# Splitting k's summed squares into two float32r parts through q's shared buffers, with the tensor queue's filler work reordered around it

A Trainium2 kernel in raw Bass, reviewed for correctness before it was run.

## The reference

~~~python
import numpy as np
import jax
import jax.numpy as jnp
def _softmax(x, axis=-1):
    return jax.nn.softmax(x, axis=axis)
def _gelu(x):
    return jax.nn.gelu(x, approximate=True)
def _silu(x):
    return jax.nn.silu(x)
def _sigmoid(x):
    return jax.nn.sigmoid(x)
def _layernorm(x, axis=-1, eps=1e-05):
    m = jnp.mean(x, axis=axis, keepdims=True)
    v = jnp.var(x, axis=axis, keepdims=True)
    return (x - m) / jnp.sqrt(v + eps)
def _scatter_add(tgt, idx, src, axis=0):
    return tgt.at[idx].add(src)
def _segment_sum(src, seg, n):
    return jax.ops.segment_sum(src, seg, n)
kernel_name = 'mk_seq_preln_d1_jaxref_r8_18ed53'
def setup_inputs(seed: int=0):
    np.random.seed(seed)
    _w = jnp.asarray
    def _L0_attn_setup():
        import jax, jax.numpy as jnp
        import numpy as np
        import math
        D_MODEL = 128
        NUM_HEADS = 16
        key = jax.random.key(seed)
        k1, k2, k3 = jax.random.split(key, 3)
        B, S = (2, 256)
        x = jax.random.normal(k1, (B, S, D_MODEL), dtype=jnp.float32)
        W_kqv = jax.random.normal(k2, (D_MODEL, 3 * D_MODEL), dtype=jnp.float32) * (1.0 / math.sqrt(D_MODEL))
        m = jax.random.normal(k3, (NUM_HEADS, 1, 1), dtype=jnp.float32)
        return {'x': x, 'W_kqv': W_kqv, 'm': m}
    _L0_attn_in = _L0_attn_setup()
    def _L0_ffn_setup():
        import jax, jax.numpy as jnp
        import numpy as np
        DIM = 128
        DEPTH = 6
        HEADS = 16
        DIM_HEAD = 64
        WINDOW = 32
        INNER = HEADS * DIM_HEAD
        DIM_INNER = int(DIM * 4 * 2 / 3)
        QK_SCALE = 8.0
        def shift_tokens(t):
            a, s = jnp.split(t, 2, -1)
            s = jnp.pad(s, ((0, 0), (1, 0), (0, 0)))[:, :-1]
            return jnp.concatenate([a, s], -1)
        def l2norm(t):
            return t / jnp.maximum(jnp.linalg.norm(t, axis=-1, keepdims=True), 1e-12)
        def rotate_half(x):
            x1, x2 = jnp.split(x, 2, -1)
            return jnp.concatenate([-x2, x1], -1)
        def rotary_tables(n):
            half = jnp.arange(0, DIM_HEAD, 2, dtype=jnp.float32)
            inv_freq = 1.0 / 10000.0 ** (half / DIM_HEAD)
            t = jnp.arange(n, dtype=jnp.float32)
            freqs = t[:, None] * inv_freq[None, :]
            freqs = jnp.concatenate([freqs, freqs], -1)
            base_scale = (half + 0.4 * DIM_HEAD) / (1.4 * DIM_HEAD)
            power = (t - n // 2) / (WINDOW // 2)
            scale = base_scale[None, :] ** power[:, None]
            scale = jnp.concatenate([scale, scale], -1)
            return (freqs, scale)
        def local_attention(q, k, v):
            b, h, n, d = q.shape
            w = WINDOW
            nw = n // w
            bq = q.reshape(b, h, nw, w, d)
            bk = k.reshape(b, h, nw, w, d)
            bv = v.reshape(b, h, nw, w, d)
            def look(t):
                p = jnp.pad(t, ((0, 0), (0, 0), (1, 0), (0, 0), (0, 0)))
                return jnp.concatenate([p[:, :, :nw], p[:, :, 1:]], axis=3)
            bk2, bv2 = (look(bk), look(bv))
            seq = jnp.arange(n).reshape(nw, w)
            seq_p = jnp.pad(seq, ((1, 0), (0, 0)), constant_values=-1)
            jt = jnp.concatenate([seq_p[:nw], seq_p[1:]], axis=1)
            it = seq[:, :, None]
            jb = jt[:, None, :]
            mask = (it < jb) | (it > jb + w) | (jb == -1)
            sim = jnp.einsum('bhwie,bhwje->bhwij', bq, bk2) * QK_SCALE
            sim = jnp.where(mask, -jnp.finfo(sim.dtype).max, sim)
            attn = jax.nn.softmax(sim, -1)
            out = jnp.einsum('bhwij,bhwje->bhwie', attn, bv2)
            return out.reshape(b, h, n, d)
        def attn_layer(x, Wqkv, qs, ksc, Wo):
            b, n, _ = x.shape
            qkv = x @ Wqkv
            q, k, v = jnp.split(qkv, 3, -1)
            sh = lambda t: t.reshape(b, n, HEADS, DIM_HEAD).transpose(0, 2, 1, 3)
            q, k, v = (sh(q), sh(k), sh(v))
            q = l2norm(q) * qs
            k = l2norm(k) * ksc
            freqs, scale = rotary_tables(n)
            cos, sin = (jnp.cos(freqs), jnp.sin(freqs))
            q = q * cos * scale + rotate_half(q) * sin * scale
            inv = 1.0 / scale
            k = k * cos * inv + rotate_half(k) * sin * inv
            out = local_attention(q, k, v)
            out = out.transpose(0, 2, 1, 3).reshape(b, n, INNER)
            return out @ Wo
        def ffn_layer(x, g, bln, W1, b1, W2, b2):
            mu = x.mean(-1, keepdims=True)
            var = ((x - mu) ** 2).mean(-1, keepdims=True)
            xn = (x - mu) / jnp.sqrt(var + 1e-05) * g + bln
            hg = xn @ W1 + b1
            a, gate = jnp.split(hg, 2, -1)
            return a * jax.nn.gelu(gate, approximate=False) @ W2 + b2
        key = jax.random.key(seed)
        ks = jax.random.split(key, 8)
        B, N = (2, 256)
        init = lambda k, shape: jax.random.normal(k, shape, jnp.float32) * 0.02
        return {'x': jax.random.normal(ks[0], (B, N, DIM), jnp.float32), 'Wqkv': init(ks[1], (DEPTH, DIM, 3 * INNER)), 'q_scale': jnp.ones((DEPTH, DIM_HEAD), jnp.float32), 'k_scale': jnp.ones((DEPTH, DIM_HEAD), jnp.float32), 'Wo': init(ks[2], (DEPTH, INNER, DIM)), 'ln_g': jnp.ones((DEPTH, DIM), jnp.float32), 'ln_b': jnp.zeros((DEPTH, DIM), jnp.float32), 'W1': init(ks[3], (DEPTH, DIM, 2 * DIM_INNER)), 'b1': jnp.zeros((DEPTH, 2 * DIM_INNER), jnp.float32), 'W2': init(ks[4], (DEPTH, DIM_INNER, DIM)), 'b2': jnp.zeros((DEPTH, DIM), jnp.float32)}
    _L0_ffn_in = _L0_ffn_setup()
    _d = {'L0_attn_x': _L0_attn_in['x'], 'L0_attn_W_kqv': _L0_attn_in['W_kqv'], 'L0_attn_m': _L0_attn_in['m'], 'L0_ffn_Wqkv': _L0_ffn_in['Wqkv'], 'L0_ffn_q_scale': _L0_ffn_in['q_scale'], 'L0_ffn_k_scale': _L0_ffn_in['k_scale'], 'L0_ffn_Wo': _L0_ffn_in['Wo'], 'L0_ffn_ln_g': _L0_ffn_in['ln_g'], 'L0_ffn_ln_b': _L0_ffn_in['ln_b'], 'L0_ffn_W1': _L0_ffn_in['W1'], 'L0_ffn_b1': _L0_ffn_in['b1'], 'L0_ffn_W2': _L0_ffn_in['W2'], 'L0_ffn_b2': _L0_ffn_in['b2']}
    _x0 = _d['L0_attn_x']
    _d['L0_attn_x'] = jax.random.normal(jax.random.fold_in(jax.random.key(seed), 1), (4, 512, 128), dtype=_x0.dtype)
    del _x0
    return _d
def reference(L0_attn_x, L0_attn_W_kqv, L0_attn_m, L0_ffn_Wqkv, L0_ffn_q_scale, L0_ffn_k_scale, L0_ffn_Wo, L0_ffn_ln_g, L0_ffn_ln_b, L0_ffn_W1, L0_ffn_b1, L0_ffn_W2, L0_ffn_b2):
    def _L0_attn_ref(x, W_kqv, m):
        import jax, jax.numpy as jnp
        import numpy as np
        import math
        D_MODEL = 128
        NUM_HEADS = 16
        B, S, D = x.shape
        H = NUM_HEADS
        hd = D // H
        scale = math.sqrt(D)
        kqv = x @ W_kqv
        k, q, v = jnp.split(kqv, 3, axis=-1)
        q = q.reshape(B, S, H, hd)
        k = k.reshape(B, S, H, hd)
        v = v.reshape(B, S, H, hd)
        rel = (jnp.arange(S)[None, :] - jnp.arange(S)[:, None]).astype(x.dtype)
        bias = m[None, :, :, :] * rel[None, None, :, :]
        score = jnp.einsum('bqhd,bkhd->bhqk', q, k) / scale + bias
        causal = jnp.tril(jnp.ones((S, S), dtype=bool))
        score = jnp.where(causal[None, None, :, :], score, -jnp.inf)
        attn = jax.nn.softmax(score, axis=-1)
        out = jnp.einsum('bhqk,bkhd->bqhd', attn, v).reshape(B, S, D)
        return out
    def _L0_ffn_ref(x, Wqkv, q_scale, k_scale, Wo, ln_g, ln_b, W1, b1, W2, b2):
        import jax, jax.numpy as jnp
        import numpy as np
        DIM = 128
        DEPTH = 6
        HEADS = 16
        DIM_HEAD = 64
        WINDOW = 32
        INNER = HEADS * DIM_HEAD
        DIM_INNER = int(DIM * 4 * 2 / 3)
        QK_SCALE = 8.0
        def shift_tokens(t):
            a, s = jnp.split(t, 2, -1)
            s = jnp.pad(s, ((0, 0), (1, 0), (0, 0)))[:, :-1]
            return jnp.concatenate([a, s], -1)
        def l2norm(t):
            return t / jnp.maximum(jnp.linalg.norm(t, axis=-1, keepdims=True), 1e-12)
        def rotate_half(x):
            x1, x2 = jnp.split(x, 2, -1)
            return jnp.concatenate([-x2, x1], -1)
        def rotary_tables(n):
            half = jnp.arange(0, DIM_HEAD, 2, dtype=jnp.float32)
            inv_freq = 1.0 / 10000.0 ** (half / DIM_HEAD)
            t = jnp.arange(n, dtype=jnp.float32)
            freqs = t[:, None] * inv_freq[None, :]
            freqs = jnp.concatenate([freqs, freqs], -1)
            base_scale = (half + 0.4 * DIM_HEAD) / (1.4 * DIM_HEAD)
            power = (t - n // 2) / (WINDOW // 2)
            scale = base_scale[None, :] ** power[:, None]
            scale = jnp.concatenate([scale, scale], -1)
            return (freqs, scale)
        def local_attention(q, k, v):
            b, h, n, d = q.shape
            w = WINDOW
            nw = n // w
            bq = q.reshape(b, h, nw, w, d)
            bk = k.reshape(b, h, nw, w, d)
            bv = v.reshape(b, h, nw, w, d)
            def look(t):
                p = jnp.pad(t, ((0, 0), (0, 0), (1, 0), (0, 0), (0, 0)))
                return jnp.concatenate([p[:, :, :nw], p[:, :, 1:]], axis=3)
            bk2, bv2 = (look(bk), look(bv))
            seq = jnp.arange(n).reshape(nw, w)
            seq_p = jnp.pad(seq, ((1, 0), (0, 0)), constant_values=-1)
            jt = jnp.concatenate([seq_p[:nw], seq_p[1:]], axis=1)
            it = seq[:, :, None]
            jb = jt[:, None, :]
            mask = (it < jb) | (it > jb + w) | (jb == -1)
            sim = jnp.einsum('bhwie,bhwje->bhwij', bq, bk2) * QK_SCALE
            sim = jnp.where(mask, -jnp.finfo(sim.dtype).max, sim)
            attn = jax.nn.softmax(sim, -1)
            out = jnp.einsum('bhwij,bhwje->bhwie', attn, bv2)
            return out.reshape(b, h, n, d)
        def attn_layer(x, Wqkv, qs, ksc, Wo):
            b, n, _ = x.shape
            qkv = x @ Wqkv
            q, k, v = jnp.split(qkv, 3, -1)
            sh = lambda t: t.reshape(b, n, HEADS, DIM_HEAD).transpose(0, 2, 1, 3)
            q, k, v = (sh(q), sh(k), sh(v))
            q = l2norm(q) * qs
            k = l2norm(k) * ksc
            freqs, scale = rotary_tables(n)
            cos, sin = (jnp.cos(freqs), jnp.sin(freqs))
            q = q * cos * scale + rotate_half(q) * sin * scale
            inv = 1.0 / scale
            k = k * cos * inv + rotate_half(k) * sin * inv
            out = local_attention(q, k, v)
            out = out.transpose(0, 2, 1, 3).reshape(b, n, INNER)
            return out @ Wo
        def ffn_layer(x, g, bln, W1, b1, W2, b2):
            mu = x.mean(-1, keepdims=True)
            var = ((x - mu) ** 2).mean(-1, keepdims=True)
            xn = (x - mu) / jnp.sqrt(var + 1e-05) * g + bln
            hg = xn @ W1 + b1
            a, gate = jnp.split(hg, 2, -1)
            return a * jax.nn.gelu(gate, approximate=False) @ W2 + b2
        for i in range(DEPTH):
            x = attn_layer(shift_tokens(x), Wqkv[i], q_scale[i], k_scale[i], Wo[i]) + x
            x = ffn_layer(shift_tokens(x), ln_g[i], ln_b[i], W1[i], b1[i], W2[i], b2[i]) + x
        return x
    x = L0_attn_x
    x = x + _L0_attn_ref(_layernorm(x, axis=-1), L0_attn_W_kqv, L0_attn_m)
    x = x + _L0_ffn_ref(_layernorm(x, axis=-1), L0_ffn_Wqkv, L0_ffn_q_scale, L0_ffn_k_scale, L0_ffn_Wo, L0_ffn_ln_g, L0_ffn_ln_b, L0_ffn_W1, L0_ffn_b1, L0_ffn_W2, L0_ffn_b2)
    return x
_drawn_inputs = setup_inputs
def setup_inputs(seed=0):
    import zlib
    import numpy as np
    out = dict(_drawn_inputs(seed))
    spreads = {'L0_ffn_q_scale': (1.0, 0.6),
     'L0_ffn_k_scale': (1.0, 0.6),
     'L0_ffn_ln_g': (1.0, 0.6),
     'L0_ffn_ln_b': (0.0, 0.8),
     'L0_ffn_b1': (0.0, 0.8),
     'L0_ffn_b2': (0.0, 0.1)}
    factors = {'L0_ffn_W1': 3.916, 'L0_ffn_W2': 3.829}
    for name, (base, spread) in spreads.items():
        noise = np.random.default_rng([zlib.crc32(name.encode()), seed]).standard_normal(out[name].shape)
        drawn = base * np.exp(spread * noise) if base else spread * noise
        out[name] = jnp.asarray(drawn.astype(out[name].dtype))
    for name, factor in factors.items():
        out[name] = (out[name] * factor).astype(out[name].dtype)
    return out
~~~

## The kernel before

This version passed the check below.

Parts that the change does not touch are left out, as marked.

~~~python
from contextlib import ExitStack
import numpy as np
import concourse.bass as bass
from concourse import mybir
F32 = mybir.dt.float32
F32R = mybir.dt.float32r
BF16 = mybir.dt.bfloat16
ALU = mybir.AluOpType
ACT = mybir.ActivationFunctionType
AX_X = mybir.AxisListType.X
P = 128
SEQS, TOK, D = 4, 512, 128
CHUNKS = TOK // P
HEADS = 16
GLOBAL_DIM = D // HEADS
GROUP = 4
SLOT = P // GROUP
MAX_ROW = 3 * GLOBAL_DIM + 4
GROUPS = SEQS * GROUP
STEPS = 2 * CHUNKS
DEPTH = 6
DIM_HEAD = 64
INNER = HEADS * DIM_HEAD
PAIRS = INNER // P
WINDOW = 32
QK_SCALE = 8.0
HALF_P = P // 2
REACH = HALF_P + WINDOW
NEAR = CHUNKS * REACH
TILES = 2 * CHUNKS
GPB = HEADS // GROUP
HALF_HEAD = DIM_HEAD // 2
FFN = int(D * 4 * 2 / 3)
FFN_TILES = [(j * P, min(P, FFN - j * P)) for j in range(-(-FFN // P))]
NF = len(FFN_TILES)
BODIES = DEPTH * SEQS
LN_EPS = 1e-5
MASKED = -1e30
NORM_SHIFT = 20
NORM_CAP = 1e12
LN_EXP = "natural_log_exp_and_others"
V_HALF = CHUNKS
Q_PARTS = 3
V_W = 2
EXTRA = {(2, 0): 79, (2, 1): 1, (3, 0): 1, (3, 1): 1, (4, 0): 1, (4, 1): 1, (5, 0): 1, (5, 1): 1, (6, 0): 1, (6, 1): 1, (7, 0): 1, (7, 1): 1, (8, 0): 1, (8, 1): 1, (9, 0): 1, (9, 1): 1, (10, 0): 1, (10, 1): 1, (11, 0): 1, (11, 1): 1, (12, 0): 1, (12, 1): 1, (13, 0): 1, (13, 1): 1, (14, 0): 1, (14, 1): 1, (15, 0): 1, (15, 1): 1}
def rotary_constants():
    half = np.arange(0, DIM_HEAD, 2, dtype=np.float32)
    inv_freq = (1.0 / np.float32(10000.0) ** (half / DIM_HEAD)).astype(np.float32)
    t = np.arange(TOK, dtype=np.float32)
    freqs = t[:, None] * inv_freq[None, :]
    freqs = np.concatenate([freqs, freqs], -1)
    base = ((half + np.float32(0.4 * DIM_HEAD)) / np.float32(1.4 * DIM_HEAD)).astype(np.float32)
    power = ((t - TOK // 2) / np.float32(WINDOW // 2)).astype(np.float32)
    scale = base[None, :] ** power[:, None]
    scale = np.concatenate([scale, scale], -1).astype(np.float32)
    inv = np.float32(1.0) / scale
    tables = [np.cos(freqs) * scale * np.float32(QK_SCALE), np.sin(freqs) * scale * np.float32(QK_SCALE),
              np.cos(freqs) * inv, np.sin(freqs) * inv]
    return np.stack([np.tile(x[:, 0:HALF_HEAD].T, (GROUP, 1)) for x in tables], 1).astype(np.float32)
def shape_constants():
# ... lines 61 to 65 left out
    near = np.tile(np.where(seen, 0.0, MASKED), (1, CHUNKS))
    first = near.copy()
    first[:, 0:WINDOW] = MASKED
    def by_rows(a):
        return np.tile(a.reshape(2, WINDOW, -1).transpose(1, 0, 2).reshape(WINDOW, -1), (GROUP, 1))
    masks = np.concatenate([by_rows(np.eye(HALF_P)), by_rows(first), by_rows(near), np.eye(P)], 1).astype(np.float32)
    strips = [np.tile(a.reshape(GROUP, SLOT, P).transpose(1, 0, 2).reshape(SLOT, -1), (GROUP, 1))
# ... lines 73 to 95 left out
LOW_Q, LOW_K, SIGN_Q, SIGN_K, M_HI_Q, M_LO_Q, M_HI_K, M_LO_K, C_EPS, C_TINY, C_SHIFT, C_ZERO = range(12)
def build_program(nc, x, w_kqv, m, w_qkv, q_scale, k_scale, w_o, ln_g, ln_b, w_1, b_1, w_2, b_2,
                  rotary, masks, blocks, wide, out):
    with ExitStack() as ctx:
        def sb(name, shape, dt=F32):
            return ctx.enter_context(nc.sbuf_tensor(name, shape, dt))
        def sem(name):
            return ctx.enter_context(nc.semaphore(name))
        ring = [ctx.enter_context(nc.psum_tensor(f"ring{i}", [P, 2, 512], F32)) for i in range(4)]
# ... lines 105 to 228 left out
        a_s2 = sem("g_scores_by_key")
        a_exp = sem("g_exp_ready")
        a_o = sem("g_attended_global")
        a_og = sem("g_group_out")
        a_ot = sem("g_group_turned")
        a_inv = sem("g_sums_inverted")
        a_oe = sem("g_heads_normed")
        a_x1 = sem("g_x_residual")
        a_yt = sem("g_y_turned")
        a_state = sem("g_state_ready")
        s_xin = sem("x_in_loaded")
        s_xs = sem("xs_ready")
        s_xhi = sem("xs_hi_written")
        s_p = [sem("q_proj"), sem("k_proj")]
        s_sq = [sem("q_squared"), sem("k_squared")]
        s_ss = [sem("q_squares_summed_and_parted"), sem("k_squares_summed")]
        s_lt = [sem("q_layer_tables"), sem("k_layer_tables")]
        s_tab = [sem("q_times_tables"), sem("k_times_tables")]
        s_rot = [sem("q_rotated"), sem("k_rotated")]
        s_n2 = [sem("q_norm2"), sem("k_norm2")]
        s_ln = [sem("q_ln"), sem("k_ln")]
        s_r = [sem("q_rnorm"), sem("k_rnorm")]
        s_fin = [sem("q_final"), sem("k_final")]
        s_v = sem("v_proj")
        s_ve = sem("v_out")
        s_s = sem("scores_for_max")
        s_mx = sem("max_ready")
        s_tm = sem("max_turned")
        s_nm = sem("max_row_ready")
        s_st = sem("turned_scores")
        s_e = sem("probs_ready")
# ... lines 260 to 287 left out
        O_BANK, TURN_BANK = bank[6], bank[7]
# ... lines 289 to 296 left out
        RING = ring_order()
        PLACE = {step: at for at, step in enumerate(RING)}
# ... lines 299 to 310 left out
        TURNS = turn_order()
        NORMS = [x for x in TURNS if x[0] in "xy"]
# ... lines 313 to 316 left out
        def _(sp):
# ... lines 318 to 349 left out
            def load_input(g, s, ready=None):
# ... lines 351 to 356 left out
                sp.dma_start(x_in[HALF_P:P, 1:TOK], state[HALF_P:P, s * TOK:(s + 1) * TOK - 1]).then_inc(s_xin, 16)
            def body(g, s, l_rest=None, l_w2=None, l_next=None, first=False, last=False):
                if l_rest is not None:
                    sp.wait_ge(f_x, g - 1)
# ... lines 361 to 397 left out
            load_input(0, 0, 1)
            def layer(l, first=False, last=False):
                body(SEQS * l, 0, l_rest=None if first else l, first=first)
                body(SEQS * l + 1, 1, l_w2=None if first else l, first=first)
# ... lines 402 to 413 left out
        PARAM_LOADS = 1 + 4 * GROUP + 3 + 2 * NF
        CONST_LOADS = 4 + 4
        @block.gpsimd
        def _(pool):
# ... lines 418 to 438 left out
            def sum_squares(n, i):
                pool.wait_ge(s_sq[i], n + 1)
                if not (isinstance(n, int) and n == 0):
                    pool.wait_ge(s_n2[i], n)
                pool.tensor_tensor(sq_sum[:, i, :], sq[:, i, 0, :], sq[:, i, 1, :], ALU.add).then_inc(s_ss[i], 1)
            def rotate(n, i, x):
                pool.wait_ge(s_tab[i], n + 1)
# ... lines 446 to 455 left out
            HALF = D // 2
# ... lines 457 to 465 left out
            def split_w1(l):
# ... lines 467 to 472 left out
                pool.wait_ge(p_w1, l + 1)
                pool.tensor_tensor(w1_lo[:], w1_raw[:], w1_hi[:].bitcast(F32), ALU.subtract).then_inc(s_w1s, 1)
            def body(g, age=2, l_next=None, last=False):
                for grp in range(GPB):
                    n = GPB * g + grp
# ... lines 478 to 503 left out
            rotary(0)
            def layer(l, first=False, last=False):
                body(SEQS * l, age=0 if first else 2)
                body(SEQS * l + 1, age=1 if first else 2)
# ... lines 508 to 516 left out
        def _(pe):
            def three(dst, lhs, rhs, stop=True):
                (lh, ll), (rh, rl) = lhs, rhs
                pe.matmul(dst, lh, rh, start=True, stop=False)
# ... lines 521 to 550 left out
            def project_group(g, k):
# ... lines 552 to 558 left out
                pe.matmul(TURN_BANK[:], (wq_pad, wk_pad)[k][:, grp * P:(grp + 1) * P], xn_t[s % 2][:],
                          start=True, stop=True).then_inc(a_proj, 1)
            def scores_by_query(g, i):
                c, pair = divmod(i, 2)
# ... lines 563 to 691 left out
            def max_banks_free(n, g, grp, age):
                if not (isinstance(n, int) and n == 0):
                    pe.wait_ge(s_lns, n)
                if grp == 1:
# ... lines 696 to 699 left out
                if grp == 2 and age > 1:
                    pe.wait_ge(f_he, NF * g - NF - 1)
            def keys_banks_free(n, g, grp, age, nxt):
                if grp == 0:
                    pe.wait_ge(s_ve, V_HALF * (2 * g + 1) + 1)
                if grp == 1:
                    pe.wait_ge(s_ve, V_HALF * (2 * g + 1) + 3)
                if grp == 2 and age > 1:
                    pe.wait_ge(f_he, NF * g - NF)
                if grp == 3 and nxt:
                    pe.wait_ge(s_ve, V_HALF * (2 * g + 2) + 2)
            def project(n, g, grp, i, parts=(0, 1)):
                if i == 0:
                    pe.wait_ge(s_w, PAIRS * (g // SEQS) + 2 * grp + 2)
                    if grp == 0:
                        pe.wait_ge(s_xs, g + 1)
                for x in parts:
                    mm = three(ring[2 + i][:, x, :], (wqk_hi[:, i, grp, x, :], wqk_lo[:, i, grp, x, :]), (xs_hi, xs_lo))
                if 1 in parts:
                    mm.then_inc(s_p[i], 1)
            def norm2_q(n):
                pe.wait_ge(s_tab[0], n + 1)
                pe.wait_ge(s_ss[0], Q_PARTS * n + 3)
                pe.matmul(bank[4], ones_r[:], ss_hi[:], start=True, stop=False)
                pe.matmul(bank[4], ones_r[:], ss_lo[:], start=False, stop=True).then_inc(s_n2[0], 1)
            def norm2_k(n):
                pe.wait_ge(s_tab[1], n + 1)
                pe.wait_ge(s_ss[1], n + 1)
                pe.matmul(bank[6], head_ones, sq_sum[:, 1, :], start=True, stop=True).then_inc(s_n2[1], 1)
            def value_tile(g, half_, c, b):
                if c == 0:
                    pe.wait_ge(s_w, PAIRS * (g // SEQS) + PAIRS // 2 * (half_ + 1))
                at = slice(half_ * INNER // 2, (half_ + 1) * INNER // 2)
                lhs = (xs_hi[:, c * P:(c + 1) * P], xs_lo[:, c * P:(c + 1) * P])
                three(bank[b], lhs, (wv_hi[:, at], wv_lo[:, at])).then_inc(s_v, 1)
            def upper_half(ap):
                return ap.bitcast(BF16)[:, 1::2]
            def max_scores(n):
                pe.wait_ge(s_fin[0], n + 1)
                pe.wait_ge(s_fin[1], n + 1)
                for b in range(2):
                    for e in range(2):
                        for r in range(GROUP):
                            pe.matmul(max_bank[r][half(e), 0:NEAR], eye_half[head_rows(r), b, :],
                                      (near_first, near_mask)[e][head_rows(r), b, :], start=(b == 0), stop=False)
                for c in range(CHUNKS):
                    for x in range(2):
                        for e in range(2):
                            for r in range(GROUP):
                                at = HALF_P * (2 * c + e)
                                mm = pe.matmul(max_bank[r][half(e), c * REACH:(c + 1) * REACH],
                                               upper_half(q_fin[head_rows(r), x, at:at + HALF_P]),
                                               upper_half(k_fin[head_rows(r), x, at:at + REACH]), start=False,
                                               stop=(c == CHUNKS - 1 and x == 1))
                mm.then_inc(s_s, 1)
            def turn_max(n):
                pe.wait_ge(s_mx, 2 * n + 2)
                for c in range(CHUNKS):
                    mm = pe.matmul(bank[7][:, c * P:(c + 1) * P], neg_max[:, c, :], eye16, start=True, stop=True)
                mm.then_inc(s_tm, 1)
            def turned_scores(n, chunks):
                if chunks[0] == 0:
                    for b in range(2):
                        for e in range(2):
                            for r in range(GROUP):
                                pe.matmul(bank[r][half(e), 0:NEAR], eye_half[head_rows(r), b, :],
                                          near_mask[head_rows(r), b, :], start=(b == 0), stop=False)
                for c in chunks:
                    for x in range(2):
# ... lines 769 to 783 left out
            def attend_part(grp, x, e, dst, fresh):
                for i in range(CHUNKS):
# ... lines 786 to 788 left out
                    for r in range(GROUP):
# ... lines 790 to 792 left out
                        yield (dst[head_rows(r), at:at + q], w, probs_t[half(e), r, i * REACH:i * REACH + q],
                               fresh and i == 0)
            def attend(n, g, grp, phase):
                if phase == 0:
                    pe.wait_ge(s_const, 16 * CONST_LOADS)
# ... lines 798 to 822 left out
            def mean(f):
                pe.wait_ge(f_sh, f + 1)
                pe.matmul(bank[5], mean_w, x_sh[:], start=True, stop=True).then_inc(f_mean, 1)
            def var(f):
                pe.wait_ge(f_sq, f + 1)
                pe.matmul(bank[5], mean_w, sq_f[:], start=True, stop=True).then_inc(f_var, 1)
            def up(f, i):
                l = f // SEQS
                at, n = FFN_TILES[i % NF]
# ... lines 832 to 847 left out
            def body(g, age=2, last=False):
                f, old = g - 1, g - 2
                for grp in range(GPB):
                    n = GPB * g + grp
                    nxt = not (last and grp == GPB - 1)
                    gn, grp_n = (g, grp + 1) if grp + 1 < GPB else (g + 1, 0)
                    max_banks_free(n, g, grp, age)
                    max_scores(n)
                    if nxt:
                        q_bank_free(n + 1, g, grp, age)
                        project(n + 1, gn, grp_n, 0)
# ... lines 859 to 863 left out
                    if grp == 2 and age > 1:
                        up(old, 5)
                    if grp == 3 and nxt:
                        value_tile(g + 1, 0, 1, 6)
                    turn_max(n)
                    if not (isinstance(n, int) and n == 0):
                        pe.wait_ge(s_nrm, n)
                    turned_scores(n, (0, 1))
                    if nxt:
                        keys_banks_free(n, g, grp, age, nxt)
                        project(n + 1, gn, grp_n, 1, parts=(0,))
                        pe.wait_ge(s_nm, n + 1)
                        project(n + 1, gn, grp_n, 1, parts=(1,))
                    turned_scores(n, (2, 3))
                    take_maxima(n)
                    if nxt:
                        pe.wait_ge(s_tab[0], n + 2)
                    if grp == 0 and age > 1:
                        up(old, 0)
                    if grp == 1 and age > 0:
                        mean(f)
                    if grp == 2 and age > 0:
                        var(f)
                    if grp == 3 and nxt:
                        value_tile(g + 1, 0, 2, 5)
                    if nxt:
                        norm2_q(n + 1)
                    attend(n, g, grp, 0)
                    if grp == 0 and age > 1:
                        up(old, 1)
                    if nxt:
                        norm2_k(n + 1)
                    if grp == 0 and age > 0:
                        out_proj(f, 1, 0)
                    if grp == 1 and age > 1:
                        up(old, 3)
                    attend(n, g, grp, 1)
                    if grp == 0:
                        if age > 1:
                            pe.wait_ge(s_ln[0], n + 2)
                            up(old, 2)
                        if age > 0:
                            out_proj(f, 1, 1)
                    if grp == 1 and age > 1:
                        up(old, 4)
                    if grp == 2 and age > 1:
                        pe.wait_ge(f_ln, g)
                        down(old, range(NF))
                    if grp == 3 and nxt:
                        pe.wait_ge(s_ln[0], n + 2)
                        value_tile(g + 1, 0, 3, 4)
                    attend(n, g, grp, 2)
                    if grp == 0:
                        if age > 1:
# ... lines 918 to 926 left out
                    if grp == 3:
                        if nxt:
                            pe.wait_ge(s_ve, V_HALF * (2 * g + 2) + 3)
                        else:
# ... lines 931 to 935 left out
            norm2_q(0)
            norm2_k(0)
            pe.wait_ge(s_tab[0], 1)
            pe.wait_ge(s_ln[0], 1)
# ... lines 940 to 983 left out
        def _(act):
# ... lines 985 to 990 left out
            def turned_x_out(s):
                act.wait_ge(a_xt, s + 1)
                act.activation(xn_t[s % 2][:], TURN_BANK[:], ACT.Copy).then_inc(a_xte, 1)
            def state_out(s):
                act.wait_ge(a_yt, s + 1)
                act.activation(state[:, s * TOK:(s + 1) * TOK], TURN_BANK[:], ACT.Copy).then_inc(a_state, 1)
            def values_out(s):
                act.wait_ge(a_v, s + 1)
# ... lines 999 to 1019 left out
            def group_out(g):
                act.wait_ge(a_o, CHUNKS * (g + 1))
                if g > 0:
                    act.wait_ge(a_ot, g)
                act.activation(o_group[:], O_BANK[:], ACT.Copy).then_inc(a_og, 1)
            act.preload_act_table_set(LN_EXP)
            act.wait_ge(s_const, 16 * CONST_LOADS)
# ... lines 1027 to 1054 left out
                if grp == 0 and s + 1 < SEQS:
                    rstd_of("x", s + 1)
                if grp == 1 and s > 0:
                    rstd_of("y", s - 1)
            state_out(SEQS - 1)
            def layer_tables(l, i):
                if not (isinstance(l, int) and l == 0):
                    act.wait_ge(s_tab[i], GPB * SEQS * l)
                for part, x, factor in ((0, 0, 0), (0, 1, 1), (1, 0, 0), (1, 1, 2)):
                    one = act.activation(tabs[:, i, part, x, :], rot_sb[:, 2 * i + part, :], ACT.Identity,
                                         scale=scales[:, i, factor, bass.ds(l, 1)])
                one.then_inc(s_lt[i], 1)
            def square(n, i):
                act.wait_ge(s_p[i], n + 1)
                if not (isinstance(n, int) and n == 0):
                    act.wait_ge(s_ss[i], Q_PARTS * n if i == 0 else n)
                act.activation(sq[:, i, :, :], ring[2 + i][:], ACT.Square).then_inc(s_sq[i], 1)
            def upper_part(n):
                act.wait_ge(s_ss[0], Q_PARTS * n + 1)
                act.activation(ss_hi[:], sq_sum[:, 0, :], ACT.Copy).then_inc(s_ss[0], 1)
            def rnorm(n, i):
                act.wait_ge(s_n2[i], n + 1)
                if not (isinstance(n, int) and n == 0):
                    act.wait_ge(s_fin[i], n)
                act.activation(r_norm[:, i, :], bank[4 + 2 * i], ACT.Ln, bias=const(C_TINY),
                               scale=float(2 ** NORM_SHIFT)).then_inc(s_ln[i], 1)
                act.wait_ge(s_ln[i], n + 1)
                act.activation(r_norm[:, i, :], r_norm[:, i, :], ACT.Exp, bias=const(C_SHIFT), scale=-0.5
                               ).then_inc(s_r[i], 1)
            def value_out(g, half_, c, b):
                if c == 0 and half_ == 1 and not (isinstance(g, int) and g == 0):
                    act.wait_ge(s_o, GPB * g)
                if c == 0 and half_ == 0 and not (isinstance(g, int) and g == 0):
                    act.wait_ge(s_o, GPB * g - GPB // 2)
                act.wait_ge(s_v, V_HALF * (2 * g + half_) + c + 1)
                act.activation(v_sb[:, c, half_ * INNER // 2:(half_ + 1) * INNER // 2], bank[b], ACT.Copy
                               ).then_inc(s_ve, 1)
            def max_row(n):
                act.wait_ge(s_tm, n + 1)
                if not (isinstance(n, int) and n == 0):
                    act.wait_ge(s_st, n)
                act.activation(neg_row[:, 0:TOK], bank[7], ACT.Copy).then_inc(s_nm, 1)
            def exps(n):
                act.wait_ge(s_st, n + 1)
                if not (isinstance(n, int) and n == 0):
                    act.wait_ge(s_o, n)
                for pair in range(2):
                    act.activation(probs_t[:, 2 * pair:2 * pair + 2, :], ring[pair][:, :, 0:NEAR], ACT.Exp
                                   ).then_inc(s_e, 1)
            def invert_sums(n):
                act.wait_ge(s_sums, n + 1)
                if not (isinstance(n, int) and n == 0):
                    act.wait_ge(s_nrm, n)
                act.activation(inv_sums[:], bank[2], ACT.Ln).then_inc(s_lns, 1)
                act.wait_ge(s_lns, n + 1)
                act.activation(inv_sums[:], inv_sums[:], ACT.Exp, scale=-1.0).then_inc(s_sum, 1)
# ... lines 1111 to 1113 left out
            def rstd_ffn(f):
                act.wait_ge(f_var, f + 1)
                act.activation(rstd_f, bank[5], ACT.Ln, bias=const(C_EPS)).then_inc(f_ln, 1)
                act.wait_ge(f_ln, f + 1)
                act.activation(rstd_f, rstd_f, ACT.Exp, scale=-0.5).then_inc(f_rstd, 1)
            def gelus(f):
                l = f // SEQS
                act.preload_act_table(ACT.Gelu)
                for i, b in ((0, 5), (1, 3), (2, 4)):
                    n = FFN_TILES[i][1]
                    act.wait_ge(f_h, 2 * NF * f + i + 1)
                    act.activation(gates[0:n, i, :], bank[b][0:n, :], ACT.Gelu, bias=b1_sb[0:n, i, bass.ds(l, 1)]
                                   ).then_inc(f_gelu, 1)
            def body(g, age=2, l_next=None, last=False):
                f, old = g - 1, g - 2
                for grp in range(GPB):
                    n = GPB * g + grp
                    nxt = not (last and grp == GPB - 1)
                    if nxt:
                        square(n + 1, 0)
                    if grp == 0:
                        value_out(g, 1, 0, 6)
                    if grp == 1:
                        value_out(g, 1, 2, 6)
                    if grp == 3 and nxt:
                        value_out(g + 1, 0, 1, 6)
                    max_row(n)
                    if nxt:
                        upper_part(n + 1)
                        square(n + 1, 1)
                    exps(n)
                    if nxt:
                        rnorm(n + 1, 0)
                    if grp == 2 and age > 0:
                        rstd_ffn(f)
                    if grp == 3 and nxt:
                        value_out(g + 1, 0, 2, 5)
                    if nxt:
                        rnorm(n + 1, 1)
                    invert_sums(n)
                    if grp == 0 and age > 1:
                        gelus(old)
                    if grp == 0:
                        value_out(g, 1, 1, 5)
                        if age > 1:
                            act.preload_act_table_set(LN_EXP)
                    if grp == 1 and age > 0:
                        square_f(f)
                    if grp == 1:
                        value_out(g, 1, 3, 4)
                    if grp == 2 and l_next is not None:
                        layer_tables(l_next, 0)
                    if grp == 2 and not last:
                        value_out(g + 1, 0, 0, 4)
                    if grp == 2 and l_next is not None:
                        layer_tables(l_next, 1)
                    if grp == 3 and nxt:
                        value_out(g + 1, 0, 3, 4)
            act.wait_ge(v0, 23)
            for i in range(2):
                layer_tables(0, i)
            for i in range(2):
                square(0, i)
            upper_part(0)
            for i in range(2):
                rnorm(0, i)
            for c, b in enumerate((5, 4, 0, 1)):
                value_out(0, 0, c, b)
            def layer(l, first=False, last=False):
                body(SEQS * l, age=0 if first else 2)
                body(SEQS * l + 1, age=1 if first else 2)
                body(SEQS * l + 2)
                body(SEQS * l + SEQS - 1, l_next=None if last else l + 1, last=last)
            layer(0, first=True)
            with act.Fori(1, DEPTH - 1) as l:
                layer(l)
            layer(DEPTH - 1, last=True)
            gelus(BODIES - 2)
            act.preload_act_table_set(LN_EXP)
# ... lines 1193 to 1196 left out
        def _(dve):
# ... lines 1198 to 1205 left out
            dve.tensor_copy(blocks_sb[:].rearrange("p a b c -> p (a b c)"), blocks_raw)
            dve.tensor_copy(ones_r[:], head_ones)
            dve.tensor_copy(mask_sb[:], mask_raw).then_inc(v0, 1)
            n = GLOBAL_DIM
# ... lines 1210 to 1214 left out
            dve.wait_ge(v0, 12)
            dve.tensor_tensor(m_lo, m_col[:], m_round[:].bitcast(F32), ALU.subtract).then_inc(v0, 1)
            dve.wait_ge(v0, 13)
            for slots in v_slots[0] + v_slots[1]:
# ... lines 1219 to 1260 left out
            def query_max(g, i):
# ... lines 1262 to 1264 left out
                dve.tensor_reduce(row_max[:, g % 2, c, at:at + SLOT + 1:SLOT], ring_pair(1, g, i)[:, :, 0:(c + 1) * P],
                                  AX_X, ALU.max, negate=True).then_inc(a_max, 1)
            def max_into_rows(g):
                dve.wait_ge(a_tn, g + 1)
# ... lines 1269 to 1316 left out
            HALF = D // 2
            dve.memset(x_in[HALF:P, 0:1], 0.0).then_inc(v0, 1)
            dve.memset(x_sh[HALF:P, 0:1], 0.0).then_inc(v0, 1)
            dve.memset(q_fin[:, :, TOK:], 0.0).then_inc(v0, 1)
            dve.memset(k_fin[:, :, 0:WINDOW], 0.0).then_inc(v0, 1)
            dve.tensor_scalar(scales[:, :, 2, :], scales[:, :, 1, :], -1.0, None, ALU.mult).then_inc(v0, 1)
            dve.wait_ge(v0, 23)
            dve.memset(scratch[:, 0:1], 0.0).then_inc(f_x, 1)
            def times_tables(n, l, i):
                dve.wait_ge(s_sq[i], n + 1)
                if l is not None:
                    dve.wait_ge(s_lt[i], l + 1)
                if not (isinstance(n, int) and n == 0):
                    dve.wait_ge(s_rot[i], n)
                    dve.wait_ge(s_fin[i], n)
                dve.tensor_tensor(by_cos[:, i, :, :], ring[2 + i][:], tabs[:, i, 0, :, :], ALU.mult)
                dve.tensor_tensor(by_sin[:, i, :, :], ring[2 + i][:], tabs[:, i, 1, :, :], ALU.mult).then_inc(s_tab[i], 1)
            def lower_part(n):
                dve.wait_ge(s_ss[0], Q_PARTS * n + 2)
                dve.tensor_tensor(ss_lo[:], sq_sum[:, 0, :], ss_hi[:].bitcast(F32), ALU.subtract).then_inc(s_ss[0], 1)
            def final(n, i):
                dve.wait_ge(s_r[i], n + 1)
                dve.wait_ge(s_rot[i], n + 1)
                if not (isinstance(n, int) and n == 0):
                    dve.wait_ge(s_st, n)
                dst = (q_fin[:, :, 0:TOK], k_fin[:, :, WINDOW:])[i]
                dve.scalar_tensor_tensor(out=dst, in0=r_norm[:, i, :].unsqueeze(1).to_broadcast([P, 2, TOK]),
                                         scalar=NORM_CAP, in1=rotated[:, i, :, :],
                                         op0=ALU.min, op1=ALU.mult).then_inc(s_fin[i], 1)
            def maxima(n):
                if not (isinstance(n, int) and n == 0):
                    dve.wait_ge(s_tm, n)
                dve.wait_ge(s_s, n + 1)
                for pair in range(2):
                    at = 2 * pair * SLOT
                    dve.tensor_reduce(neg_max[:, :, at:at + SLOT + 1:SLOT].rearrange("p c h -> p h c"),
                                      max_ring[pair][:, :, 0:NEAR].rearrange("p h (c k) -> p h c k", c=CHUNKS),
                                      AX_X, ALU.max, negate=True).then_inc(s_mx, 1)
            def shifted_input(g):
                dve.wait_ge(s_xin, 32 * (g + 1))
                dve.tensor_copy(xs_hi, x_in[:]).then_inc(s_xhi, 1)
                dve.wait_ge(s_xhi, g + 1)
                dve.tensor_tensor(xs_lo, x_in[:], xs_hi.bitcast(F32), ALU.subtract).then_inc(s_xs, 1)
            def normalise_out(n, grp):
                dve.wait_ge(s_sum, n + 1)
# ... lines 1362 to 1364 left out
            def first_half(g):
                at = (g % SEQS) * TOK
                dve.wait_ge(f_wa, g + 1)
                dve.tensor_tensor(state[:, bass.ds(at, TOK)], bank[5], state[:, bass.ds(at, TOK)], ALU.add
                                  ).then_inc(f_part, 1)
            def mid(f):
                at = (f % SEQS) * TOK
                dve.wait_ge(f_wb, f + 1)
                dve.wait_ge(f_part, f + 1)
                dve.tensor_tensor(state[:, bass.ds(at, TOK)], bank[7], state[:, bass.ds(at, TOK)], ALU.add
                                  ).then_inc(f_mid, 1)
            def centre(f):
                dve.wait_ge(f_mean, f + 1)
                dve.tensor_tensor(x_cen[:], x_sh[:], bank[5], ALU.subtract).then_inc(f_cen, 1)
            def norm_ffn(f):
                l = f // SEQS
# ... lines 1381 to 1387 left out
                dve.scalar_tensor_tensor(out=y_lo, in0=y_f[:], scalar=shift, in1=y_hi.bitcast(F32),
                                         op0=ALU.add, op1=ALU.subtract).then_inc(f_ylo, 1)
            def value(f, j):
                l = f // SEQS
                n = FFN_TILES[j][1]
                dve.wait_ge(f_h, 2 * NF * f + NF + j + 1)
                dve.wait_ge(f_gelu, NF * (f + 1))
                dve.scalar_tensor_tensor(out=gates[0:n, j, :], in0=bank[(7, 3, 6)[j]][0:n, :],
                                         scalar=b1_sb[0:n, NF + j, bass.ds(l, 1)], in1=gates[0:n, j, :],
                                         op0=ALU.add, op1=ALU.mult).then_inc(f_he, 1)
            def residual(f):
# ... lines 1399 to 1401 left out
                dve.wait_ge(f_mid, f + 1)
                dve.scalar_tensor_tensor(out=state[:, bass.ds(at, TOK)], in0=bank[5],
                                         scalar=vecs[:, 2, bass.ds(l, 1)], in1=state[:, bass.ds(at, TOK)],
                                         op0=ALU.add, op1=ALU.add).then_inc(f_x, 1)
            def body(g, age=2, last=False):
                f, old = g - 1, g - 2
                for grp in range(GPB):
                    n = GPB * g + grp
                    nxt = not (last and grp == GPB - 1)
                    l = None if grp + 1 < GPB else (g + 1) // SEQS
                    maxima(n)
                    if grp == 2 and age > 1:
                        value(old, 2)
                    if nxt:
                        times_tables(n + 1, l, 0)
                        lower_part(n + 1)
                        times_tables(n + 1, l, 1)
                    if grp == 2 and not last:
                        dve.wait_ge(s_p[1], GPB * (g + 1))
                        dve.wait_ge(s_v, V_HALF * (2 * g + 2))
                        shifted_input(g + 1)
                    if grp == 1 and age > 0:
                        centre(f)
                    if nxt:
                        final(n + 1, 0)
                    if grp == 1 and age > 1:
                        value(old, 0)
                    if grp == 3 and age > 0:
                        norm_ffn(f)
                    if nxt:
                        final(n + 1, 1)
                    if grp == 0 and age > 0:
                        mid(f)
                    if grp == 1 and age > 1:
                        value(old, 1)
                    if grp == 2 and age > 1:
                        residual(old)
                    normalise_out(n, grp)
                    if grp == 3:
                        first_half(g)
            shifted_input(0)
            times_tables(0, 0, 0)
            lower_part(0)
            times_tables(0, 0, 1)
            for i in range(2):
                final(0, i)
            body(0, age=0)
            body(1, age=1)
            with dve.Fori(2, BODIES - 1) as g:
                body(g)
            body(BODIES - 1, last=True)
            f = BODIES - 1
            mid(f)
            centre(f)
            for j in range(NF):
                value(f - 1, j)
            residual(f - 1)
            norm_ffn(f)
            for j in range(NF):
                value(f, j)
            residual(f)
            for i in range(SEQS * CHUNKS):
                dve.wait_ge(o_t, i // 4 + 1)
                dve.tensor_tensor(x_tok[:, i, :], x_tok[:, i, :], bank[(i // 4) % 2][:, (i % 4) * P:(i % 4 + 1) * P],
                                  ALU.add).then_inc(o_e, 1)
_INS = ['L0_attn_x', 'L0_attn_W_kqv', 'L0_attn_m', 'L0_ffn_Wqkv', 'L0_ffn_q_scale', 'L0_ffn_k_scale', 'L0_ffn_Wo',
        'L0_ffn_ln_g', 'L0_ffn_ln_b', 'L0_ffn_W1', 'L0_ffn_b1', 'L0_ffn_W2', 'L0_ffn_b2']
def kernel(**inputs):
    import concourse.bacc as bacc
    from concourse.bass_utils import run_bass_kernel_spmd
    nc = bacc.Bacc("TRN2", target_bir_lowering=False, num_devices=1)
    arrays, args = {}, []
    masks, blocks, wide = shape_constants()
    host = [(name, np.ascontiguousarray(inputs[name])) for name in _INS]
    host += [("rotary", rotary_constants()), ("masks", masks), ("blocks", blocks), ("wide", wide)]
    for name, a in host:
        arrays[f"in_{name}"] = a
        args.append(nc.dram_tensor(f"in_{name}", a.shape, mybir.dt.from_np(a.dtype), kind="ExternalInput").ap())
    out = nc.dram_tensor("out_0", (SEQS, TOK, D), F32, kind="ExternalOutput").ap()
# ... lines 1481 to 1484 left out
~~~

## The change

The k norm's column sum was a float32 matmul on `sq_sum[:, 1, :]`. It becomes two float32r matmuls on an upper and a lower part, as q's already is. The parts reuse `ss_hi` and `ss_lo`, with `s_n2[0]` and `s_n2[1]` handing the buffers back and forth. Because k's parts are ready later, `norm2_k` moves down the tensor queue by group, and the FFN tiles `up(old, 1)` and `up(old, 3)` move ahead of the first attend phase to fill the gap.

~~~diff
--- before.py
+++ after.py
@@ -39,11 +39,11 @@
 NORM_SHIFT = 20
 NORM_CAP = 1e12
 LN_EXP = "natural_log_exp_and_others"
 V_HALF = CHUNKS
-Q_PARTS = 3
+PARTS = 3
 V_W = 2
-EXTRA = {(2, 0): 79, (2, 1): 1, (3, 0): 1, (3, 1): 1, (4, 0): 1, (4, 1): 1, (5, 0): 1, (5, 1): 1, (6, 0): 1, (6, 1): 1, (7, 0): 1, (7, 1): 1, (8, 0): 1, (8, 1): 1, (9, 0): 1, (9, 1): 1, (10, 0): 1, (10, 1): 1, (11, 0): 1, (11, 1): 1, (12, 0): 1, (12, 1): 1, (13, 0): 1, (13, 1): 1, (14, 0): 1, (14, 1): 1, (15, 0): 1, (15, 1): 1}
+EXTRA = {(2, 0): 77, (2, 1): 1, (3, 0): 1, (3, 1): 1, (4, 0): 1, (4, 1): 1, (5, 0): 1, (5, 1): 1, (6, 0): 1, (6, 1): 1, (7, 0): 1, (7, 1): 1, (8, 0): 1, (8, 1): 1, (9, 0): 1, (9, 1): 1, (10, 0): 1, (10, 1): 1, (11, 0): 1, (11, 1): 1, (12, 0): 1, (12, 1): 1, (13, 0): 1, (13, 1): 1, (14, 0): 1, (14, 1): 1, (15, 0): 1, (15, 1): 1}
 def rotary_constants():
     half = np.arange(0, DIM_HEAD, 2, dtype=np.float32)
     inv_freq = (1.0 / np.float32(10000.0) ** (half / DIM_HEAD)).astype(np.float32)
     t = np.arange(TOK, dtype=np.float32)
@@ -240,9 +240,9 @@
         s_xs = sem("xs_ready")
         s_xhi = sem("xs_hi_written")
         s_p = [sem("q_proj"), sem("k_proj")]
         s_sq = [sem("q_squared"), sem("k_squared")]
-        s_ss = [sem("q_squares_summed_and_parted"), sem("k_squares_summed")]
+        s_ss = [sem("q_squares_summed_and_parted"), sem("k_squares_summed_and_parted")]
         s_lt = [sem("q_layer_tables"), sem("k_layer_tables")]
         s_tab = [sem("q_times_tables"), sem("k_times_tables")]
         s_rot = [sem("q_rotated"), sem("k_rotated")]
         s_n2 = [sem("q_norm2"), sem("k_norm2")]
@@ -718,15 +718,16 @@
                 if 1 in parts:
                     mm.then_inc(s_p[i], 1)
             def norm2_q(n):
                 pe.wait_ge(s_tab[0], n + 1)
-                pe.wait_ge(s_ss[0], Q_PARTS * n + 3)
+                pe.wait_ge(s_ss[0], PARTS * n + 3)
                 pe.matmul(bank[4], ones_r[:], ss_hi[:], start=True, stop=False)
                 pe.matmul(bank[4], ones_r[:], ss_lo[:], start=False, stop=True).then_inc(s_n2[0], 1)
             def norm2_k(n):
                 pe.wait_ge(s_tab[1], n + 1)
-                pe.wait_ge(s_ss[1], n + 1)
-                pe.matmul(bank[6], head_ones, sq_sum[:, 1, :], start=True, stop=True).then_inc(s_n2[1], 1)
+                pe.wait_ge(s_ss[1], PARTS * n + 3)
+                pe.matmul(bank[6], ones_r[:], ss_hi[:], start=True, stop=False)
+                pe.matmul(bank[6], ones_r[:], ss_lo[:], start=False, stop=True).then_inc(s_n2[1], 1)
             def value_tile(g, half_, c, b):
                 if c == 0:
                     pe.wait_ge(s_w, PAIRS * (g // SEQS) + PAIRS // 2 * (half_ + 1))
                 at = slice(half_ * INNER // 2, (half_ + 1) * INNER // 2)
@@ -887,18 +888,22 @@
                     if grp == 3 and nxt:
                         value_tile(g + 1, 0, 2, 5)
                     if nxt:
                         norm2_q(n + 1)
-                    attend(n, g, grp, 0)
                     if grp == 0 and age > 1:
                         up(old, 1)
-                    if nxt:
+                    if grp == 1 and age > 1:
+                        up(old, 3)
+                    attend(n, g, grp, 0)
+                    if grp == 0 and nxt:
                         norm2_k(n + 1)
                     if grp == 0 and age > 0:
                         out_proj(f, 1, 0)
-                    if grp == 1 and age > 1:
-                        up(old, 3)
+                    if grp == 1 and nxt:
+                        norm2_k(n + 1)
                     attend(n, g, grp, 1)
+                    if grp > 1 and nxt:
+                        norm2_k(n + 1)
                     if grp == 0:
                         if age > 1:
                             pe.wait_ge(s_ln[0], n + 2)
                             up(old, 2)
@@ -1066,13 +1071,17 @@
                 one.then_inc(s_lt[i], 1)
             def square(n, i):
                 act.wait_ge(s_p[i], n + 1)
                 if not (isinstance(n, int) and n == 0):
-                    act.wait_ge(s_ss[i], Q_PARTS * n if i == 0 else n)
+                    act.wait_ge(s_ss[i], PARTS * n)
                 act.activation(sq[:, i, :, :], ring[2 + i][:], ACT.Square).then_inc(s_sq[i], 1)
-            def upper_part(n):
-                act.wait_ge(s_ss[0], Q_PARTS * n + 1)
-                act.activation(ss_hi[:], sq_sum[:, 0, :], ACT.Copy).then_inc(s_ss[0], 1)
+            def upper_part(n, i):
+                act.wait_ge(s_ss[i], PARTS * n + 1)
+                if i == 1:
+                    act.wait_ge(s_n2[0], n + 1)
+                elif not (isinstance(n, int) and n == 0):
+                    act.wait_ge(s_n2[1], n)
+                act.activation(ss_hi[:], sq_sum[:, i, :], ACT.Copy).then_inc(s_ss[i], 1)
             def rnorm(n, i):
                 act.wait_ge(s_n2[i], n + 1)
                 if not (isinstance(n, int) and n == 0):
                     act.wait_ge(s_fin[i], n)
@@ -1138,12 +1147,13 @@
                     if grp == 3 and nxt:
                         value_out(g + 1, 0, 1, 6)
                     max_row(n)
                     if nxt:
-                        upper_part(n + 1)
+                        upper_part(n + 1, 0)
                         square(n + 1, 1)
                     exps(n)
                     if nxt:
+                        upper_part(n + 1, 1)
                         rnorm(n + 1, 0)
                     if grp == 2 and age > 0:
                         rstd_ffn(f)
                     if grp == 3 and nxt:
@@ -1173,9 +1183,10 @@
             for i in range(2):
                 layer_tables(0, i)
             for i in range(2):
                 square(0, i)
-            upper_part(0)
+            for i in range(2):
+                upper_part(0, i)
             for i in range(2):
                 rnorm(0, i)
             for c, b in enumerate((5, 4, 0, 1)):
                 value_out(0, 0, c, b)
@@ -1330,11 +1341,11 @@
                     dve.wait_ge(s_rot[i], n)
                     dve.wait_ge(s_fin[i], n)
                 dve.tensor_tensor(by_cos[:, i, :, :], ring[2 + i][:], tabs[:, i, 0, :, :], ALU.mult)
                 dve.tensor_tensor(by_sin[:, i, :, :], ring[2 + i][:], tabs[:, i, 1, :, :], ALU.mult).then_inc(s_tab[i], 1)
-            def lower_part(n):
-                dve.wait_ge(s_ss[0], Q_PARTS * n + 2)
-                dve.tensor_tensor(ss_lo[:], sq_sum[:, 0, :], ss_hi[:].bitcast(F32), ALU.subtract).then_inc(s_ss[0], 1)
+            def lower_part(n, i):
+                dve.wait_ge(s_ss[i], PARTS * n + 2)
+                dve.tensor_tensor(ss_lo[:], sq_sum[:, i, :], ss_hi[:].bitcast(F32), ALU.subtract).then_inc(s_ss[i], 1)
             def final(n, i):
                 dve.wait_ge(s_r[i], n + 1)
                 dve.wait_ge(s_rot[i], n + 1)
                 if not (isinstance(n, int) and n == 0):
@@ -1413,10 +1424,11 @@
                     if grp == 2 and age > 1:
                         value(old, 2)
                     if nxt:
                         times_tables(n + 1, l, 0)
-                        lower_part(n + 1)
+                        lower_part(n + 1, 0)
                         times_tables(n + 1, l, 1)
+                        lower_part(n + 1, 1)
                     if grp == 2 and not last:
                         dve.wait_ge(s_p[1], GPB * (g + 1))
                         dve.wait_ge(s_v, V_HALF * (2 * g + 2))
                         shifted_input(g + 1)
@@ -1440,10 +1452,11 @@
                     if grp == 3:
                         first_half(g)
             shifted_input(0)
             times_tables(0, 0, 0)
-            lower_part(0)
+            lower_part(0, 0)
             times_tables(0, 0, 1)
+            lower_part(0, 1)
             for i in range(2):
                 final(0, i)
             body(0, age=0)
             body(1, age=1)
~~~

## The check

The check is the build for the chip, then a run in the instruction-level simulator with its race detector on. The run must end, and the outputs must be finite and agree with the reference within bounds. The ways it can end:

A. it passes
B. a data race: two accesses to the same memory (SBUF, PSUM or DRAM) that nothing orders, a PSUM bank conflict among them
C. a semaphore race: a wait that different increments can meet, or an increment or clear that is not ordered with a wait and can change what the wait sees
D. deadlock or hang: instructions wait on each other for ever, whether the build finds the cycle, the simulator stops, or the run times out
E. NaN or inf turns up in an output or on the way
F. wrong values: finite, but they differ from the reference by more than the check allows
G. a read of memory that was never written or still holds another tile's data, or an access out of bounds
H. the build refuses the kernel: no space, an operand or instruction that the hardware rules do not allow, or a check of the builder such as low-precision accumulation
I. the chip stops the program with an error

## The review, before the run

**Shared `ss_hi` / `ss_lo`.** `upper_part(n, 1)` waits `s_n2[0] >= n + 1`, so `norm2_q(n)` has read both parts. That matmul had itself waited for `lower_part(n, 0)`. `upper_part(n, 0)` waits `s_n2[1] >= n`, so `norm2_k(n - 1)` is done. Each `lower_part` follows its `upper_part` through `PARTS * n + 2`. Safe.

**`s_ss[1]` counts.** There are three increments per n: Pool, ScalarE (waits 3n+1) and VectorE (waits 3n+2). `norm2_k` waits 3n+3. Pool's next increment waits `s_n2[1]`, so the increments are totally ordered. `square(n, 1)` waits 3n, which is met. The prologue gives 1, 2, 3 for n = 0. Safe.

**`sq_sum[:, 1]`.** Its readers are now ScalarE and VectorE. Both finish before `s_n2[1]`, on which `sum_squares` still waits. Safe.

**Deadlock.** ScalarE runs `exps(n)`, `upper_part(n+1, 1)`, `rnorm(n+1, 0)`. The middle one needs `norm2_q(n+1)`, which needs only `lower_part(n+1, 0)`, and that comes earlier on VectorE. `norm2_k` then needs `lower_part(n+1, 1)`. `rnorm(n+1, 1)` comes before `invert_sums(n)`, so a cycle would need attend phase 0 or 1 to wait on the inverted sums. Nothing shown suggests that. No cycle found.

**Dtypes and PSUM flags.** `ones_r` is already used with these parts, and start/stop on `bank[6]` is right. Precision matches q's path. `EXTRA` 79 to 77 concerns the first phase. Its use is not shown and it looks like tuning.

**Moved `up(old, 1)`, group 0.** `gelus` pairs tile 1 with `bank[3]`, so this call writes bank 3. `turned_scores(n)` fills `bank[r]` for r = 0..3, and `exps(n)` reads `ring[pair][:, :, 0:NEAR]`, so bank 3 is `ring[1][:, 1, :]`. It is live until the second exp ends.

Previously `attend(n, g, grp, 0)` came first. It reads `probs_t`, so it must wait on `s_e`. Now the queue runs `take_maxima(n)`, a wait on `s_tab[0]`, `up(old, 0)`, `norm2_q(n+1)`, `up(old, 1)`. `norm2_q` waits only for `s_tab[0]` and `s_ss[0]`. The ScalarE part of `s_ss[0]` is `upper_part(n+1, 0)`, issued before `square(n+1, 1)` and before `exps(n)`. Nothing visible orders the matmul after the exp.

ScalarE has the 1024-element square and two 768-element exps still to run, so the overlap is real. It would overwrite scores of the last head row group. The PSUM page of the Trainium skill also makes any matmul write against a ScalarE read in one bank and quadrant a collision.

**Moved `up(old, 3)`, group 1.** `value` reads tile 3 from `(7, 3, 6)[0]`, which is bank 7. Bank 7 is `ring[3][:, 1, :]`, holding k's projection for n+1. `times_tables(n+1, l, 1)` reads all of `ring[3]` twice. The old order put `norm2_k(n+1)` first, with `pe.wait_ge(s_tab[1], n + 2)`. Now `up(old, 3)` precedes that wait. The only VectorE event before it, after `times_tables(n+1, l, 0)`, is `lower_part(n+1, 0)`, which VectorE runs before those two 1024-element multiplies. This is a second unordered write against a read.

**Could `up` guard itself?** Part of its body is not shown. Elsewhere bank guards stand at the call site: `pe.wait_ge(s_ln[0], n + 2)` before `up(old, 2)`, and `s_tab[0]` before `up(old, 0)`. `up(f, i)` receives no n. The last two FFNs run after the loop: f = 22 would correspond to n = 96, where `s_e` ends at 192. A wait derived from f would hang there unless it were conditional. A guard inside is unlikely.

**Other moved work.** Group 0 still has `norm2_k` before `out_proj(f, 1, 0)` into bank 7. `up(old, 4)` still follows attend phases 0 and 1. `value_tile(..., 3, 4)` keeps its `s_ln[0]` wait. These are fine.

Least trusted: the two moved `up` calls, bank 3 first. Age > 1 begins at body 2, so the run gets that far before it would show.

Chances: A 0.15, B 0.75, C 0.01, D 0.03, E 0.01, F 0.03, G 0.01, H 0.005, I 0.005.

Forecast: B

## The result

The version failed with a data race.

~~~text
PsumBankConflict: PSUM bank conflict (core 0): Activation READ(ring1) and the earlier PE WRITE(ring1) both use PSUM bank 3, partitions 0-31, and nothing orders them: the earlier instruction is PE instruction #5683 and engine Activation is only synchronized with PE instructions through #5677. Two engines may not access one 2048-byte PSUM bank within the same 32-partition quadrant at the same time, reads included and whether or not their bytes overlap (here partitions 0-127 on PE and 0-127 on Activation): the bank is one single-ported RAM per partition and the hardware does not arbitrate. On trn2 the NEFF runs to completion and NRT reports TRAINIUM_NC_ERROR_TYPE_PSUM_COLLISION (NRT_EXEC_COMPLETED_WITH_ERR, code 1004), a colliding read can return corrupted data and a colliding Activation or DVE write is mostly dropped; measured for every pairing of a PE write, an Activation read or write and a DVE read or write in one block, clean across quadrants and across banks. Order the two with a semaphore wait, or put them on different banks. (neuron-cc's scheduler fences such pairs, in a pass concourse does not run; Tile serializes the accesses to each PSUM bank.)
Prior Instruction I-8070 :  PE Matmult out=[dt.float32@ring1_set+512:[[1024, 128], [1, 512]]] in=[dt.float32r@parts_sb_set+1024:[[2048, 128], [1, 512]], dt.float32r@w1_hi_set+469:[[682, 128], [1, 128]]] start_tensor_calc=True stop_tensor_calc=False tile_size=(128, 128) tile_position=(0, 0) 
Current Instruction I-11592 : ACT Activation out=[dt.float32@probs_t_set+768:[[1536, 128], [1, 768]]] in=[dt.float32@ring1_set:[[1024, 128], [512, 2], [1, 384]], 0, 1, 0] func=ActivationFunctionType.Exp  update:S[probs_ready]++1
~~~

## The repair

A later version passed the same check. Against the failing version:

~~~diff
--- before.py
+++ after.py
@@ -883,27 +883,28 @@
                         up(old, 0)
                     if grp == 1 and age > 0:
                         mean(f)
                     if grp == 2 and age > 0:
                         var(f)
                     if grp == 3 and nxt:
                         value_tile(g + 1, 0, 2, 5)
                     if nxt:
                         norm2_q(n + 1)
+                    attend(n, g, grp, 0)
                     if grp == 0 and age > 1:
                         up(old, 1)
-                    if grp == 1 and age > 1:
-                        up(old, 3)
-                    attend(n, g, grp, 0)
                     if grp == 0 and nxt:
                         norm2_k(n + 1)
                     if grp == 0 and age > 0:
                         out_proj(f, 1, 0)
+                    if grp == 1 and age > 1:
+                        pe.wait_ge(s_tab[1], n + 2)
+                        up(old, 3)
                     if grp == 1 and nxt:
                         norm2_k(n + 1)
                     attend(n, g, grp, 1)
                     if grp > 1 and nxt:
                         norm2_k(n + 1)
                     if grp == 0:
                         if age > 1:
                             pe.wait_ge(s_ln[0], n + 2)
                             up(old, 2)
~~~

## Which parts matter

Each of these was run through the same check:

- only the part of the repair at lines 892 to 896 (from `if grp == 0 and age > 1:`) of the failing version: deadlocked ("DeadlockException: Deadlock detected! / simulate(): machine quiescent with 5 timeline(s) still parked — deadlock: /   core 0 I-11656: parked on SemWait { wait: SyncWait { sync_type: semaphore, id: 145, ant_name: Some("q_proj"), wait_mode: sem_ge_imm, wait_value: Some(12), wait_reg: None }, receive_overhead_ns: 4 }")
- only the part of the repair at lines 901 to 901 (from `if grp == 1 and nxt:`) of the failing version: failed with a data race, as before

## Why

**What the tool caught.** The PE write goes to `ring1_set+512`, the second bank of `ring[1]`, which the tool calls PSUM bank 3. Its weights start at `w1_hi_set+469`. `FFN` is 341, so the gate half of a 682-wide row starts at 341, and tile 1 starts 128 further, at 469. That makes it the first matmul of `up(old, 1)`. The ScalarE instruction is an Exp that reads both banks of `ring1`, 384 columns each, and writes `probs_t` at 768. It is the `pair == 1` half of `exps(n)`.

**Why nothing orders them.** Bank 3 holds turned scores from `turned_scores(n)` until that Exp has read them. The old queue ran `norm2_q(n + 1)`, then `attend(n, g, grp, 0)`, then `up(old, 1)`. Attend consumes `probs_t`, so it stands behind the exps, and an in-order queue kept `up(old, 1)` behind them too. The change put `up(old, 1)` before attend.

What remained in front, after the scores, was `up(old, 0)`, part of whose body is left out, and `norm2_q(n + 1)`, with its waits on `s_tab[0]` and `s_ss[0]`. ScalarE's share of `s_ss[0]` is `upper_part(n + 1, 0)`, which ScalarE runs before `square(n + 1, 1)` and `exps(n)`. The matmul could therefore start while the scores were still to be read, and in the simulated order it did come first.

The tool says ScalarE knows of PE only through #5677, and the write is #5683. If only matmuls are counted, three for `up(old, 0)`, two for `norm2_q` and the first of `up(old, 1)` fill that gap exactly. This fits a last synchronisation at the end of the scores, though the numbering rule is not shown.

**The repair.** Its first part puts `attend(n, g, grp, 0)` back before `up(old, 1)` and removes the early `up(old, 3)`. Its second part puts `up(old, 3)` back later, behind `pe.wait_ge(s_tab[1], n + 2)`.

The second part alone still races, so the first part removes the reported fault. It is a cure: a wait already in the queue again holds the write back.

The first part alone deadlocks because the bodies no longer compute tile 3 of the FFN. In body 2, `old` is 0. Assuming each `up` adds one to `f_h`, tiles 0, 1, 2 and 4 make four. VectorE's `value(0, 1)`, in group 1, waits for `2 * NF * f + NF + j + 1` = 5. The fifth increment can only come from `up(old, 5)`, which PE runs in group 2 after `max_banks_free`. That guard waits for `f_he` at `NF * g - NF - 1` = 2, and the second `f_he` comes from `value(0, 1)`.

PE and VectorE thus wait on each other, with PE stopped before `project(11, 0)`. That projection would give the twelfth `q_proj`, and by the code shown the parked wait for 12 in the message is ScalarE's, at `square(11, 0)`. ScalarE is in order, so it had already passed `exps(8)` and `exps(9)` with no conflict reported.

**Bank 7.** By the code shown, which leaves out part of `up`, the early `up(old, 3)` was a second fault. It writes the bank that holds k's projection, `ring[3][:, 1, :]`, before VectorE's `times_tables(n + 1, l, 1)` and ScalarE's `square(n + 1, 1)` are known to have read it. In the passing version before the change, `norm2_k(n + 1)` and its `s_tab[1]` wait stood first. The added wait restores that order. No run shows this conflict by itself: the repair without the `s_tab[1]` wait, and the repair with only `up(old, 1)` moved back, were not run.

**Unrelated lines.** The sharing of `ss_hi` and `ss_lo`, the `PARTS` counts, the two-matmul `norm2_k`, its later places by group, and `EXTRA` all stay in the passing version.

The evidence does not print the trip of the failing Exp, and the waits inside `attend` are in lines left out.

## On a chip

It could do harm: the PSUM page of the Trainium skill says a PE write and a ScalarE read in one bank and quadrant at the same time raise a collision error, and the colliding read mostly returns wrong data. By the code, a write that finishes before the Exp starts would also feed FFN pre-activations to the softmax in place of scores. No chip run is shown.

## The review in hindsight

The review was right. The deciding step was to map `up(old, 1)` to bank 3 through the `gelus` pairing, see that bank as the second half of `ring[1]` that `exps(n)` reads, and then ask what `norm2_q(n+1)` really waits for: "Nothing visible orders the matmul after the exp." The tool names exactly that write and that Exp. Asking whether `up` could carry its own guard narrowed the main way out.

The bank 7 suspicion agrees with the repair, but no run isolates it. There the review calls `lower_part(n+1, 0)` "The only VectorE event before it" and names VectorE alone as a reader at risk. ScalarE's `square(n + 1, 1)` also reads `ring[2 + i][:]`, hence bank 7, and comes after `upper_part(n + 1, 0)` in ScalarE's queue. That reader was equally unordered, so the account of the second hazard was incomplete.

## What to carry to other kernels

When work is moved up an in-order queue, list the waits it used to stand behind, those inside neighbouring calls included, and find for each bank it writes which of them covered each reader, on every engine. Here `attend` guarded bank 3 for `up(old, 1)` with no wait at the call itself. When an instruction is removed or moved, also recount the semaphore it increments: the partial repair that dropped `up(old, 3)` deadlocked.
